# A change to a kernel

A Trainium2 kernel in Tile for eight cores. Each change is traced through the code before it is run; then its result is given, and at the end why.

## The inputs

From the reference program:

~~~python
kernel_name = 'mk_conv_attn_hybrid_d2_conv_nhwc256_r2_bd814d'
~~~

The reference program's inputs, by name, type and shape, before any split over the cores:

~~~text
x: bfloat16 [4, 32, 32, 128]
L0_conv_Wq: bfloat16 [128, 128]
L0_conv_Wk: bfloat16 [128, 128]
L0_conv_Wv: bfloat16 [128, 128]
L0_conv_w_lr: bfloat16 [128]
L0_conv_w_forget: bfloat16 [128]
L0_conv_w_eta: bfloat16 [128]
L0_conv_w1_0: bfloat16 [128, 256]
L0_conv_w2_0: bfloat16 [256, 128]
L0_conv_w1_1: bfloat16 [128, 256]
L0_conv_w2_1: bfloat16 [256, 128]
L1_attn_Wt: bfloat16 [128, 32]
L1_attn_Wx: bfloat16 [128, 32]
L1_attn_bh: bfloat16 [32]
L1_attn_Wa: bfloat16 [32, 1]
L1_attn_ba: bfloat16 [1]
L1_ffn_Wr: bfloat16 [128, 8]
L1_ffn_br: bfloat16 [8]
L1_ffn_ln_g: bfloat16 [8, 128]
L1_ffn_ln_b: bfloat16 [8, 128]
L1_ffn_W1: bfloat16 [8, 128, 512]
L1_ffn_b1: bfloat16 [8, 512]
L1_ffn_W2: bfloat16 [8, 512, 128]
L1_ffn_b2: bfloat16 [8, 128]
~~~

## The kernel

This version passes the check below. Parts that the changes do not touch are left out, as marked.

~~~python
import math
import ml_dtypes
import numpy as np
import concourse.bass as bass
from concourse import mybir
AF = mybir.ActivationFunctionType
ALU = mybir.AluOpType
AX = mybir.AxisListType
BF = mybir.dt.bfloat16
F32 = mybir.dt.float32
PSUM = bass.MemoryType.PSUM
GC1 = math.sqrt(2.0 / math.pi)
GA = 0.044715
NT = 32
# ... lines 15 to 17 left out
def _consts():
# ... lines 19 to 30 left out
    band = ((p[:, None] <= s[None, :]) & (s[None, :] <= p[:, None] + 31)).astype(np.float32)
# ... lines 32 to 41 left out
def kernel(tc, ins, outs):
    nc = tc.nc
    pe, ve, ac, gp, sp = nc.tensor, nc.vector, nc.scalar, nc.gpsimd, nc.sync
    half = nc.partition_id() % 2
    half_ve = half
# ... lines 47 to 53 stand in the diff
        n = in_.shape[0]
        if e not in ph_:
            ph_[e] = cst.tile([128, 8], F32, name="pw%d" % len(ph_))
            gp.memset(ph_[e][:], e)
        if pre is not None:
            ve.tensor_scalar(out, in_, pre[0], None, pre[1])
            in_ = out
        gp.tensor_tensor(out, in_, ph_[e][0:n, 0 : in_.shape[1]], ALU.pow)
    def mm(out, lhsT, rhs, start, stop, skip=False):
        return pe.matmul(out, lhsT, rhs, start=start, stop=stop, skip_group_check=skip)
    with tc.tile_pool(name="cst", bufs=1) as cst:
        eyef = cst.tile([128, 128], F32, name="eyef")
        eyeb = cst.tile([128, 128], BF, name="eyeb")
        band = cst.tile([128, 160], BF, name="band")
# ... lines 68 to 74 stand in the diff
        wq = cst.tile([128, 128], BF, name="wq")
        wv = cst.tile([128, 128], BF, name="wv")
        w10 = cst.tile([128, 256], BF, name="w10")
        a_w = cst.tile([128, 2, 128], BF, name="a_w")
# ... lines 79 to 81 left out
        dum = cst.tile([1, 4], F32, name="dum")
        ve.memset(dum[:], 0.0)
        ac.activation(dum[0:1, 0:1], dum[0:1, 1:2], AF.Gelu_apprx_tanh)
        sp.dma_start(out=xall[:, 0:4, :], in_=xv[:, 0:4, :])
        ac.dma_start(out=xall[:, 4:8, :], in_=xv[:, 4:8, :])
        gp.dma_start(out=eyeb[:], in_=cb_d[:, 0:128])
        sp.dma_start(out=g4[:], in_=cf_d[:, 0:128])
        ac.dma_start(out=wkx[:, 0:128], in_=ins["L0_conv_Wk"][:, :])
        for i, n in enumerate(("L0_conv_w_lr", "L0_conv_w_forget", "L0_conv_w_eta")):
            (sp, ac, gp)[i].dma_start(out=wkx[:, 128 + i : 129 + i], in_=ins[n].rearrange("(a b) -> a b", b=1))
        sp.dma_start(out=lg[:].rearrange("p a b -> p (a b)"), in_=cf_d[:, 128:640])
        ac.dma_start(out=wv[:], in_=ins["L0_conv_Wv"][:, :])
        sp.dma_start(out=ind[:].rearrange("p a b -> p (a b)"), in_=cf_d[:, 640:896])
        sp.dma_start(out=w10[:], in_=ins["L0_conv_w1_0"][:, :])
        sp.dma_start(out=a_w[:], in_=ins["L0_conv_w2_0"].rearrange("(c p) d -> p c d", p=128))
# ... lines 97 to 103 stand in the diff
        bh4 = cst.tile([128, 1], BF, name="bh4")
        wabd = cst.tile([128, 4], BF, name="wabd")
        w1 = cst.tile([128, 8, 512], BF, name="w1")
        w2 = cst.tile([128, 8, 4, 128], BF, name="w2")
        wr_b = cst.tile([128, 8], BF, name="wr_b")
        br_b = cst.tile([1, 8], BF, name="br_b")
        lngb = cst.tile([8, 2, 128], BF, name="lngb")
        b1r = cst.tile([32, 128], BF, name="b1r")
        b2r = cst.tile([8, 128], BF, name="b2r")
        onesr = cst.tile([1, 128], BF, name="onesr")
        gp.memset(wabd[:], 0.0)
        gp.memset(onesr[:], 1.0)
        loads = []
        ld = lambda o, i: loads.append((o, i))
        ld(xwin[:, 1:4, :], xf[bass.ds(half * 512 + 112, 384), :].rearrange("(g p) c -> p g c", p=128))
        ld(xwin[0:16, 0, :], xf[bass.ds(half * 496, 16), :])
        ld(xwin[16:128, 0, :], xf[bass.ds(half * 512, 112), :])
        ld(xwin[0:16, 4, :], xf[bass.ds(half * 512 + 496, 16), :])
        ld(xwin[16:32, 4, :], xf[bass.ds(half * 496 + 512, 16), :])
        ld(wq[:], ins["L0_conv_Wq"][:, :])
        ld(lngb[:, 0, :], ins["L1_ffn_ln_g"][:, :])
        ld(lngb[:, 1, :], ins["L1_ffn_ln_b"][:, :])
        ld(b1r[:], ins["L1_ffn_b1"].rearrange("e (c p) -> (e c) p", p=128))
# ... lines 127 to 133 stand in the diff
            ld(bh4[32 * g : 32 * g + 32, :], ins["L1_attn_bh"].rearrange("(a b) -> a b", b=1))
            ld(wabd[32 * g : 32 * g + 32, g : g + 1], ins["L1_attn_Wa"][:, :])
        ld(wr_b[:], ins["L1_ffn_Wr"][:, :])
        ld(br_b[:], ins["L1_ffn_br"].rearrange("(a b) -> a b", a=1))
        ld(b2r[:], ins["L1_ffn_b2"][:, :])
        for o, i in loads[0:6]:
            sp.dma_start(out=o, in_=i)
        del loads[0:6]
        for e in range(8):
            ld(w1[:, e, :], ins["L1_ffn_W1"][e, :, :])
            ld(w2[:, e, :, :], ins["L1_ffn_W2"][e, :, :].rearrange("(c p) d -> p c d", p=128))
# ... lines 145 to 149 left out
        gnsb = cst.tile([128, 2], F32, name="gnsb")
        coef = lambda n, w=32: cst.tile([128, w], F32, name=n)
        sT, omf, eta, bt, b2, rb, rb2, soe, ooe = (coef(n) for n in ("sT", "omf", "eta", "bt", "b2", "rb", "rb2", "soe", "ooe"))
        al, bpre = coef("al", 33), coef("bpre", 33)
        kbT = cst.tile([128, 1024], BF, name="kbT")
# ... lines 155 to 161 stand in the diff
        bT = cst.tile([128, 8], BF, name="bT")
        ks31 = cst.tile([64, 128], BF, name="ks31")
        qtok = cst.tile([128, 5, 128], BF, name="qtok")
        v32 = lambda t: t[:].rearrange("p (t i) -> p t i", i=32)
        bc = lambda c, a, n: c[:, a : a + n, None].to_broadcast([128, n, 32])
        with tc.tile_pool(name="su", bufs=1) as su, tc.tile_pool(name="sups", bufs=1, space=PSUM) as sups:
            st = su.tile([128, 2, 6], F32, name="st")
# ... lines 169 to 175 left out
            mv = su.tile([128, 2], F32, name="mv")
# ... lines 177 to 281 left out
            wn = [128, 128, 128, 128, 32]
# ... lines 283 to 305 left out
        ET = mybir.EngineType
        with (
            tc.tile_pool(name="sc", bufs=1) as sc,
            tc.tile_pool(name="scps", bufs=1, space=PSUM) as scps,
            tc.manual_schedule(engines={ET.PE, ET.Activation, ET.DVE, ET.Pool}),
        ):
            gc = sc.tile([128, 8, 1024], BF, name="gc")
            hist = sc.tile([128, 8, 256], BF, name="hist")
            def tk(shape):
                return scps.tile(shape, F32, name="tk", tag="tk", bufs=3)
# ... lines 316 to 350 left out
            A, B, D = a_w[:], b_w[:], d_w[:]
# ... lines 352 to 363 left out
            def pa_prefetch(pa, t):
# ... lines 365 to 369 left out
                for j in range(nh):
                    rows = 32 * ((t - 2) % 4 + 1) if j == nh - 1 else 128
# ... lines 372 to 375 left out
            def st_(shape, name, dt=BF, bufs=2):
                return sc.tile(shape, dt, name=name, tag=name, bufs=bufs)
# ... lines 378 to 388 left out
            U = {"A": flat(A), "B": B, "D": flat(D)}
            us = sc.tile([128, 256], F32, name="us", tag="us", bufs=2)
            ve.tensor_scalar(us[:], U["D"], ooe[:, 0:1], None, ALU.mult)
            vD = None
            for t in range(NT):
                tok = slice(32 * t, 32 * t + 32)
                last = t == NT - 1
                rs_ = (t + 1) % 8 == 0
# ... lines 397 to 402 left out
                p1 = scps.tile([128, 32], F32, name="ph", tag="ph", bufs=1)
# ... lines 404 to 406 left out
                h1 = st_([128, 32], "h1")
# ... lines 408 to 416 left out
                if last:
# ... lines 418 to 421 left out
                    fpre = sc.tile([128, 256], F32, name="fpre")
# ... lines 423 to 434 left out
                g1 = st_([128, 64], "g1")
# ... lines 436 to 441 left out
                p2 = scps.tile([128, 32], F32, name="ph", tag="ph", bufs=1)
# ... lines 443 to 475 left out
                p3 = scps.tile([128, 32], F32, name="ph", tag="ph", bufs=1)
# ... lines 477 to 503 left out
                td = tk([32, 128])
                mm(td[:], dh1[:], eyeb[:], True, True)
                dh1t = st_([32, 128], "dh1t")
                ac.activation(dh1t[:], td[:], AF.Copy)
                da0 = st_([64, 128], "da0", BF, 4)
                ve.tensor_tensor(da0[:], pd0[:], d0t[:], ALU.mult)
                for o, i in loads[2 * t : 2 * t + 2] if t < NT - 1 else loads[2 * t :]:
                    sp.dma_start(out=o, in_=i)
                for c in range(0 if last else 2):
                    sp.dma_start(
                        out=hist[32 * (t % 4) : 32 * (t % 4) + 32, t // 4, 128 * c : 128 * c + 128],
# ... lines 515 to 526 stand in the diff
                    mm(pgd[:, 128 * c : 128 * c + 128], gdh[:, 128 * c : 128 * c + 128], gdh[:, 256:384], True, True)
                for f in pre[len(pre) - late :] if late else []:
                    f()
# ... lines 530 to 552 stand in the diff
                tail = {}
                if not last:
                    if vD is None:
                        nvD = vds
                    else:
                        nvD = st_([128, 256], "vD", F32)
                        gp.tensor_tensor(nvD[:], vD[:], vds[:], ALU.add)
                    if rs_:
                        sc_ = st_([128, 256], "vD", F32)
                        gp.tensor_scalar(sc_[:], nvD[:], bpre[:, t + 1 : t + 2], 0.0, ALU.mult, ALU.add)
                        nvD = sc_
                    vD = nvD
                    us = st_([128, 256], "us", F32)
                    gp.tensor_scalar(us[:], new["D"][:], ooe[:, t + 1 : t + 2], 0.0, ALU.mult, ALU.add)
                    gp.tensor_tensor(us[:], us[:], vD[:], ALU.add)
                    for f in pool_extra[0:1]:
                        f()
                    del pool_extra[0:1]
                    if t == 10:
                        gp.tensor_tensor(ks[:], ktok[:], cc_[:, :, 31:32].to_broadcast([128, 8, 128]), ALU.mult)
                        for c in range(2):
                            sp.dma_start(out=ks31[32 * c : 32 * c + 32, :], in_=ks[96:128, 7, :])
                    hold = {}
                    def tr(p, n, i, new=new):
                        for c in range(2):
                            mm(p[:, 256 * i + 128 * c : 256 * i + 128 * c + 128], new[n][:, 128 * c : 128 * c + 128], eyeb[:], True, True)
                    DT = st_([128, 256], "DT")
                    def Dtr(hold=hold, tr=tr):
                        hold["D"] = tk([128, 256])
                        tr(hold["D"], "D", 0)
                    def DTc(DT=DT, hold=hold, t=t, rs_=rs_):
                        if rs_:
                            ac.activation(DT[:], hold["D"][:], AF.Copy)
                        else:
                            ac.activation(DT[:], hold["D"][:], AF.Copy, scale=b2[:, t + 1 : t + 2])
# ... lines 588 to 590 left out
                    def Btr(tr=tr, hold=hold):
                        tr(hold["p"], "B", 1)
                    ABn = st_([128, 2, 256], "ABT")
                    def ABTc(ABn=ABn, hold=hold):
                        ac.activation(ABn[:].rearrange("p a b -> p (a b)"), hold["p"][:], AF.Copy)
# ... lines 596 to 599 left out
                        npiece += 1
                    pa = npa
                U = new
# ... lines 603 to 668 stand in the diff
                    mm(p[:], W[:, 128 * c : 128 * c + 128], src[:, a:b], True, True)
                    ac.activation(g[:, c, a:b], p[:], AF.Gelu_apprx_tanh)
            return g
# ... lines 672 to 745 stand in the diff
        def hadd(eng, r0, n):
            dst = sub_ap(H, r0 * (R + 1), [[R + 1, n], [32, 5], [1, 32]])
# ... lines 748 to 899 stand in the diff
~~~

## The check

Each version is built for the chip and then run in the instruction-level simulator with its race detector on. The run must end, and the outputs must be finite and agree with the reference within bounds. A version can fail by a data race, a semaphore race, a deadlock, NaN or inf, wrong values, a read of memory that it has not written, or a refusal by the build. The simulator fills memory that was never written with NaN and refuses most reads of bytes that still belong to an earlier tile. Tile gives a tile its slot at its first write; tiles of one tag take their slots in the order in which the code first writes them, while other ready work may be reordered; a deadlock over slots is found when the kernel is built.

## Change 1, to the kernel above

~~~diff
--- before.py
+++ after.py
@@ -47,7 +47,7 @@
     cf_np, cb_np, mk_np = _consts()
     cf_d = nc.inline_tensor(cf_np, "constf")
     cb_d = nc.inline_tensor(cb_np, "constb")
-    mk_d = nc.inline_tensor(mk_np, "constm")
+    mk_d = nc.inline_tensor(mk_np.astype(ml_dtypes.bfloat16), "constm")
     xf = ins["x"].rearrange("b h w c -> (b h w) c")
     ph_ = {}
     def powr(out, in_, pre, e):
@@ -68,7 +68,7 @@
         g4 = cst.tile([128, 128], F32, name="g4")
         lg = cst.tile([128, 4, 128], F32, name="lg")
         ind = cst.tile([128, 8, 32], F32, name="ind")
-        maskt = cst.tile([128, 32, 4], F32, name="maskt")
+        maskt = cst.tile([128, 32, 4], BF, name="maskt")
         xall = cst.tile([128, 8, 128], BF, name="xall")
         xv = xf.rearrange("(j p) c -> p j c", p=128)
         wkx = cst.tile([128, 131], BF, name="wkx")
@@ -97,7 +97,8 @@
         sp.dma_start(out=b_w[:], in_=ins["L0_conv_w1_1"][:, :])
         sp.dma_start(out=d_w[:], in_=ins["L0_conv_w2_1"].rearrange("(c p) d -> p c d", p=128))
         gp.memset(glp[:], 0.0)
-        xown = cst.tile([128, 4, 128], BF, name="xown")
+        xown = cst.tile([128, 2, 2, 128], BF, name="xown")
+        xnat = cst.tile([128, 4, 128], BF, name="xnat")
         xwin = cst.tile([128, 5, 128], BF, name="xwin")
         wt4 = cst.tile([128, 32], BF, name="wt4")
         wx4 = cst.tile([128, 32], BF, name="wx4")
@@ -127,7 +128,9 @@
         ld(eyef[:], cf_d[:, 896:1024])
         ld(band[:], cb_d[:, 128:288])
         ld(maskt[:].rearrange("p a b -> p (a b)"), mk_d[bass.ds(half, 1), :, :].rearrange("a p f -> (a p) f"))
-        ld(xown[:], xf[bass.ds(half * 512, 512), :].rearrange("(p g) c -> p g c", g=4))
+        ld(xnat[:], xf[bass.ds(half * 512, 512), :].rearrange("(g p) c -> p g c", p=128))
+        for h in range(2):
+            ld(xown[:, h, :, :], xf[bass.ds(half * 512 + 256 * h, 256), :].rearrange("(p g) c -> p g c", g=2))
         ld(wt4[:], ins["L1_attn_Wt"][:, :])
         ld(wx4[:], ins["L1_attn_Wx"][:, :])
         for g in range(4):
@@ -155,7 +158,7 @@
         kvbT = cst.tile([128, 1024], BF, name="kvbT")
         cc_ = cst.tile([128, 8, 32], F32, name="cc")
         c2 = cst.tile([128, 8, 32], F32, name="c2")
-        fw = cst.tile([128, 4, 256], BF, name="fw")
+        mine = [cst.tile([128, 2, 128], BF, name="mine%d" % i) for i in range(2)]
         fws = cst.tile([128, 4, 256], BF, name="fws")
         w1g = cst.tile([128, 8, 512], BF, name="w1g")
         gT = cst.tile([128, 8], F32, name="gT")
@@ -515,12 +518,16 @@
                         in_=da0[32 * c : 32 * c + 32, :],
                     )
                 new = {n: st_([128, 256], "w" + n) for n in "ABD"}
+                hc = bass.ds(half * 128, 128)
                 def upd(v, name):
                     w = new[name]
+                    if last:
+                        i = "0ABD".index(name)
+                        ve.scalar_tensor_tensor(w[:, 0:128], U[name][:, hc], ooe[:, t : t + 1], v[:, hc], ALU.mult, ALU.add)
+                        ve.tensor_scalar(mine[i // 2][:, i % 2, :], w[:, 0:128], bpre[:, 32:33], None, ALU.mult)
+                        return
                     ve.scalar_tensor_tensor(w[:], U[name], ooe[:, t : t + 1], v, ALU.mult, ALU.add)
-                    if last:
-                        ve.tensor_scalar(fw[:, 1 + "AB".index(name), :], w[:], bpre[:, 32:33], None, ALU.mult)
-                    elif rs_:
+                    if rs_:
                         ve.tensor_scalar(w[:], w[:], bpre[:, t + 1 : t + 2], None, ALU.mult)
                 pgd = tk([128, 256])
                 for c in range(2):
@@ -530,23 +537,25 @@
                 for c in range(2):
                     mm(vA[:, 128 * c : 128 * c + 128], g0t[:, 128 * c : 128 * c + 128], dh1t[:], t == 0 and c == 0, False, True)
                 upd(vA, "A")
-                vds = st_([128, 256], "vds", F32)
-                ac.activation(vds[:], pgd[:], AF.Copy)
-                gp.tensor_tensor(new["D"][:], us[:], vds[:], ALU.add)
-                if last:
-                    gp.tensor_scalar(fw[:, 3, :], new["D"][:], bpre[:, 32:33], 0.0, ALU.mult, ALU.add)
-                elif rs_:
+                if not last:
+                    vds = st_([128, 256], "vds", F32)
+                    ac.activation(vds[:], pgd[:], AF.Copy)
+                    gp.tensor_tensor(new["D"][:], us[:], vds[:], ALU.add)
+                if rs_ and not last:
                     gp.tensor_scalar(new["D"][:], new["D"][:], bpre[:, t + 1 : t + 2], 0.0, ALU.mult, ALU.add)
                 if last:
+                    pfl = tk([128, 256])
                     for c in range(2):
-                        pfl = tk([128, 128])
-                        mm(pfl[:], ks31[32 * c : 32 * c + 32, :], da0[32 * c : 32 * c + 32, :], True, True)
-                        cs = slice(128 * c, 128 * c + 128)
-                        ve.tensor_tensor(fw[:, 0, cs], fpre[:, cs], pfl[:], ALU.add)
+                        mm(pfl[:, 128 * c : 128 * c + 128], ks31[32 * c : 32 * c + 32, :], da0[32 * c : 32 * c + 32, :], True, True)
+                    ve.tensor_tensor(mine[0][:, 0, :], fpre[:, hc], pfl[:, hc], ALU.add)
                 if not last:
                     mm(npa[:], da0[:], glp[:, t + 1].rearrange("p a b -> p (a b)"), False, True, True)
                 mm(vB, gdh[:, 384:512], hd[:], t == 0, False, True)
                 upd(vB, "B")
+                if last:
+                    wD = new["D"]
+                    ve.tensor_tensor(wD[:, 0:128], us[:, hc], pgd[:, hc], ALU.add)
+                    ve.tensor_scalar(mine[1][:, 1, :], wD[:, 0:128], bpre[:, 32:33], None, ALU.mult)
                 if rs_ and not last:
                     for v in (vA, vB):
                         ac.activation(v, v, AF.Copy, scale=bpre[:, t + 1 : t + 2])
@@ -603,66 +612,94 @@
         rest(tc, nc, locals())
 def rest(tc, nc, L):
     pe, ve, ac, gp, sp = nc.tensor, nc.vector, nc.scalar, nc.gpsimd, nc.sync
+    ET = mybir.EngineType
     powr = L["powr"]
     mm, ins, outs, cst = L["mm"], L["ins"], L["outs"], L["cst"]
-    eyeb, eyef, fw, fws, gnsb = L["eyeb"], L["eyef"], L["fw"], L["fws"], L["gnsb"]
-    xown, xwin, wq = L["xown"], L["xwin"], L["wq"]
+    eyeb, eyef, mine, fws = L["eyeb"], L["eyef"], L["mine"], L["fws"]
+    xown, xnat, xwin = L["xown"], L["xnat"], L["xwin"]
+    w1, w1g, w2, gT, bT, dum = L["w1"], L["w1g"], L["w2"], L["gT"], L["bT"], L["dum"]
     NW = 544
-    with tc.tile_pool(name="r", bufs=1) as r, tc.tile_pool(name="rps", bufs=1, space=PSUM) as rps:
+    wn = [128, 128, 128, 128, 32]
+    f3 = lambda t: t.rearrange("p a b -> p (a b)")
+    with (
+        tc.tile_pool(name="r", bufs=1) as r,
+        tc.tile_pool(name="rps", bufs=1, space=PSUM) as rps,
+        tc.manual_schedule(engines={ET.PE}),
+    ):
         big = lambda shape=(128, 512), dt=F32: rps.tile(list(shape), dt, name="big", tag="big", bufs=4)
-        acc_ = lambda shape=(128, 512), dt=F32: rps.tile(list(shape), dt, name="acc_", tag="acc_", bufs=4)
-        f3 = lambda t: t.rearrange("p a b -> p (a b)")
-        mine = r.tile([128, 512], BF, name="mine")
-        every = r.tile([128, 8, 512], BF, name="every")
-        ve.tensor_copy(mine[:], f3(fw[:])[:, bass.ds(L["half_ve"] * 512, 512)])
-        wn = [128, 128, 128, 128, 32]
-        qtok = L["qtok"]
-        lngb, b1r, w1, w1g, gT, bT = L["lngb"], L["b1r"], L["w1"], L["w1g"], L["gT"], L["bT"]
+        acc_ = lambda shape=(128, 512), dt=F32: rps.tile(list(shape), dt, name="acc_", tag="acc_", bufs=3)
+        one = lambda shape=(128, 512), dt=F32: rps.tile(list(shape), dt, name="one", tag="one", bufs=1)
+        sb = lambda shape, name, dt=F32: r.tile(shape, dt, name=name)
+        every = [sb([128, 8, 2, 128], "every%d" % i, BF) for i in range(2)]
+        with tc.collective(replica_groups=[list(range(8))], shared_outs=[every[0][:], every[1][:]], sems=2) as col:
+            for i in range(2):
+                col.remote_dma_broadcast_einops(
+                    every[i][:].rearrange("p r a b -> p r (a b)"),
+                    f3(mine[i][:]),
+                    remote_sem=col.sems[i],
+                    repeat="R p f -> S p R f",
+                )
+            for i in range(2):
+                col.wait_inc(col.sems[i], 16, acquire=[every[i][:]])
         pgb = big([128, 2, 8], BF)
         for i in range(2):
-            pe.transpose(pgb[:, i, :], lngb[:, i, :], eyeb[0:8, 0:8])
+            pe.transpose(pgb[:, i, :], L["lngb"][:, i, :], eyeb[0:8, 0:8])
         ve.tensor_copy(gT[:], pgb[:, 0, :])
         ve.tensor_copy(bT[:], pgb[:, 1, :])
-        pb1 = big([128, 32], BF)
-        pe.transpose(pb1[:], b1r[:], eyeb[0:32, 0:32])
-        b1s = r.tile([128, 32], F32, name="b1s")
-        ve.tensor_copy(b1s[:], pb1[:])
         pqT = big([128, 1024], BF)
         for w in range(5):
             n = wn[w]
-            pe.transpose(pqT[:, 128 * w : 128 * w + n], qtok[0:n, w, :], eyeb[0:n, 0:n])
-        qT = r.tile([128, NW], BF, name="qT")
+            pe.transpose(pqT[:, 128 * w : 128 * w + n], L["qtok"][0:n, w, :], eyeb[0:n, 0:n])
+        qT = sb([128, NW], "qT", BF)
         ac.activation(qT[:], pqT[:, 0:NW], AF.Copy)
+        pb1 = big([128, 32], BF)
+        pe.transpose(pb1[:], L["b1r"][:], eyeb[0:32, 0:32])
+        b1s = sb([128, 32], "b1s")
+        ve.tensor_copy(b1s[:], pb1[:])
+        pbr = big([128, 8])
+        mm(pbr[:], L["onesr"][:], L["br_b"][:], True, True)
+        brs = sb([128, 8], "brs")
+        ve.tensor_copy(brs[:], pbr[:])
+        qeye = sb([128, 128], "qeye", BF)
+        ve.tensor_scalar(qeye[:], eyeb[:], 0.25, None, ALU.mult)
+        pXa = one([128, 2, 128])
+        pXb = acc_([128, 3, 128])
+        pN = [acc_([128, 2, 128]) for _ in range(2)]
+        pX = [pXa[:, 0, :], pXa[:, 1, :], pXb[:, 0, :], pXb[:, 1, :], pXb[0:32, 2, :]]
+        for w in range(5):
+            n = wn[w]
+            mm(pX[w], eyeb[0:n, 0:n], xwin[0:n, w, :], w in (0, 2), False, True)
+        for g in range(4):
+            mm(pN[g // 2][:, g % 2, :], eyeb[:], xnat[:, g, :], g % 2 == 0, False, True)
+        pbb = big([128, 32])
+        for e in range(8):
+            for c in range(4):
+                mm(pbb[:, 4 * e + c : 4 * e + c + 1], w1[:, e, 128 * c : 128 * c + 128], bT[:, e : e + 1], True, True)
+        b1f = sb([128, 32], "b1f")
+        ve.tensor_tensor(b1f[:], pbb[:], b1s[:], ALU.add)
         for e in range(8):
             ve.tensor_scalar(w1g[:, e, :], w1[:, e, :], gT[:, e : e + 1], None, ALU.mult)
-        wrf = r.tile([128, 8], F32, name="wrf")
+        wrf = sb([128, 8], "wrf")
         gp.tensor_copy(wrf[:], L["wr_b"][:])
-        pbr = big([128, 8])
-        mm(pbr[:], L["onesr"][:], L["br_b"][:], True, True)
-        brs = r.tile([128, 8], F32, name="brs")
-        ve.tensor_copy(brs[:], pbr[:])
-        qp = r.tile([128, 192], BF, name="qp")
+        qp = sb([128, 192], "qp", BF)
         gp.memset(qp[:], 0.0)
-        mv = r.tile([128, 5, 2], F32, name="mv2")
-        ve.memset(mv[:], 1.0)
-        qeye = r.tile([128, 128], BF, name="qeye")
-        ve.tensor_scalar(qeye[:], eyeb[:], 0.25, None, ALU.mult)
-        with tc.collective(replica_groups=[list(range(8))], shared_outs=[every[:]], sems=1) as col:
-            (recv,) = col.sems
-            col.remote_dma_broadcast_einops(every[:], mine[:], remote_sem=recv, repeat="R p f -> S p R f")
-            col.wait_inc(recv, 16, acquire=[every[:]])
+        mv = sb([128, 5, 2], "mv2")
+        gp.memset(mv[:], 1.0)
+        warm = big()
+        for i in range(8):
+            mm(warm[:], eyeb[:], w1[:, i % 8, :], True, True)
         def mean(i, eng):
-            pm = big([128, 256])
+            pm = big([128, 2, 128])
             for b in range(4):
-                mm(pm[:], qeye[:], every[:, 2 * b + i // 2, 256 * (i % 2) : 256 * (i % 2) + 256], b == 0, b == 3)
+                mm(pm[:], qeye[:], every[i // 2][:, 2 * b : 2 * b + 2, i % 2, :], b == 0, b == 3)
             if eng is ac:
-                ac.activation(fws[:, i, :], pm[:], AF.Copy)
+                ac.activation(fws[:, i, :], f3(pm[:]), AF.Copy)
             else:
-                ve.tensor_copy(fws[:, i, :], pm[:])
+                ve.tensor_copy(fws[:, i, :], f3(pm[:]))
             return fws[:, i, :]
         splits = [(0, 272), (272, 544)]
         def mlp_up(W, src, name):
-            g = r.tile([128, 2, NW], BF, name=name)
+            g = sb([128, 2, NW], name, BF)
             for a, b in splits:
                 for c in range(2):
                     p = big([128, 272])
@@ -672,74 +709,74 @@
         W10 = mean(0, ac)
         A = mean(1, ve)
         g0 = mlp_up(W10, qT, "mg0")
-        B = mean(2, ve)
-        h1 = r.tile([128, NW], BF, name="mh1")
+        h1 = sb([128, NW], "mh1", BF)
+        ph = []
         for a, b in splits:
             p = big([128, 272])
             mm(p[:], eyeb[:], qT[:, a:b], True, False)
+            ph.append(p)
+        B = mean(2, ve)
+        for (a, b), p in zip(splits, ph):
             for c in range(2):
                 mm(p[:], A[:, 128 * c : 128 * c + 128], g0[:, c, a:b], False, c == 1)
             ve.tensor_copy(h1[:, a:b], p[:])
         D = mean(3, ve)
         g1 = mlp_up(B, h1, "mg1")
-        dum = L["dum"]
         ac.activation(dum[0:1, 0:1], g1[0:1, 1, NW - 1 : NW], AF.Exp)
-        pX = acc_([128, 4, 128])
-        pX4 = acc_([32, 128])
-        pO = [acc_([128, 2, 128]) for _ in range(2)]
-        def tok_sum(dst, a, n, lhs_x, x_in, first, close):
-            mm(dst, lhs_x, x_in, first, False, True)
-            mm(dst, h1[:, a], eyeb[:], False, False, True)
+        wcol = [slice(128 * w, 128 * w + wn[w]) for w in range(5)]
+        ncol = [slice(16 + 128 * g, 144 + 128 * g) for g in range(4)]
+        for w in range(5):
+            mm(pX[w], h1[:, wcol[w]], eyeb[:], False, False, True)
+        for g in range(4):
+            mm(pN[g // 2][:, g % 2, :], h1[:, ncol[g]], eyeb[:], False, False, True)
+        dcol = lambda c: D[:, 128 * c : 128 * c + 128]
+        for w in range(5):
             for c in range(2):
-                mm(dst, g1[:, c, a], D[:, 128 * c : 128 * c + 128], False, close and c == 1, True)
-        for w in range(5):
-            n = wn[w]
-            dst = pX[:, w, :] if w < 4 else pX4[:]
-            tok_sum(dst, slice(128 * w, 128 * w + n), n, eyeb[0:n, 0:n], xwin[0:n, w, :], w in (0, 4), True)
+                mm(pX[w], g1[:, c, wcol[w]], dcol(c), False, c == 1, True)
         for g in range(4):
-            tok_sum(pO[g // 2][:, g % 2, :], slice(16 + g, 528, 4), 128, eyeb[:], xown[:, g, :], g % 2 == 0, False)
-        xlw = r.tile([128, 5, 128], BF, name="xlw")
-        st = r.tile([128, 5, 6], F32, name="st2")
-        rsd = r.tile([128, 5], F32, name="rsd")
-        nmr = r.tile([128, 5], F32, name="nmr")
-        pxl = big([128, 1024], BF)
-        for w in range(5):
-            n = wn[w]
-            src = pX[:, w, :] if w < 4 else pX4[:]
-            ve.bn_stats(st[0:n, w, :], src)
-        for w in range(5):
-            ve.bn_aggr(mv[0 : wn[w], w, :], st[0 : wn[w], w, :])
-        powr(rsd[:], f3(mv[:, :, 1:2]), (1e-5, ALU.add), -0.5)
-        ve.scalar_tensor_tensor(nmr[:], f3(mv[:, :, 0:1]), -1.0, rsd[:], ALU.mult, ALU.mult)
-        for w in range(5):
-            n = wn[w]
-            src = pX[:, w, :] if w < 4 else pX4[:]
-            if w in (1, 3):
-                ac.activation(xlw[0:n, w, :], src, AF.Identity, bias=nmr[0:n, w : w + 1], scale=rsd[0:n, w : w + 1])
+            for c in range(2):
+                mm(pN[g // 2][:, g % 2, :], g1[:, c, ncol[g]], dcol(c), False, False, True)
+        xlw = sb([128, 5, 128], "xlw", BF)
+        st = sb([128, 5, 6], "st2")
+        rsd = sb([128, 5], "rsd")
+        nmr = sb([128, 5], "nmr")
+        xlT = sb([128, NW], "xlT", BF)
+        for ws in ((0, 1), (2, 3, 4)):
+            for w in ws:
+                ve.bn_stats(st[0 : wn[w], w, :], pX[w])
+            for w in ws:
+                ve.bn_aggr(mv[0 : wn[w], w, :], st[0 : wn[w], w, :])
+            s = slice(ws[0], ws[-1] + 1)
+            powr(rsd[:, s], f3(mv[:, s, 1:2]), (1e-5, ALU.add), -0.5)
+        for ws in ((0, 1), (2, 3, 4)):
+            s = slice(ws[0], ws[-1] + 1)
+            ve.scalar_tensor_tensor(nmr[:, s], f3(mv[:, s, 0:1]), -1.0, rsd[:, s], ALU.mult, ALU.mult)
+            pxl = big([128, 1024], BF)
+            for w in ws:
+                n = wn[w]
+                if w in (1, 3):
+                    ac.activation(xlw[0:n, w, :], pX[w], AF.Identity, bias=nmr[0:n, w : w + 1], scale=rsd[0:n, w : w + 1])
+                else:
+                    ve.tensor_scalar(xlw[0:n, w, :], pX[w], mv[0:n, w, 0:1], rsd[0:n, w : w + 1], ALU.subtract, ALU.mult)
+                pe.transpose(pxl[:, 128 * w : 128 * w + n], xlw[0:n, w, :], eyeb[0:n, 0:n])
+            if ws[0] == 0:
+                ac.activation(xlT[:, 0:256], pxl[:, 0:256], AF.Copy)
             else:
-                ve.tensor_scalar(xlw[0:n, w, :], src, mv[0:n, w, 0:1], rsd[0:n, w : w + 1], ALU.subtract, ALU.mult)
-            pe.transpose(pxl[:, 128 * w : 128 * w + n], xlw[0:n, w, :], eyeb[0:n, 0:n])
-        xlT = r.tile([128, NW], BF, name="xlT")
-        ac.activation(xlT[:, 0:272], pxl[:, 0:272], AF.Copy)
-        ve.tensor_copy(xlT[:, 272:NW], pxl[:, 272:NW])
-        pbb = big([128, 32])
-        for e in range(8):
-            for c in range(4):
-                mm(pbb[:, 4 * e + c : 4 * e + c + 1], w1[:, e, 128 * c : 128 * c + 128], bT[:, e : e + 1], True, True)
-        b1f = r.tile([128, 32], F32, name="b1f")
-        ve.tensor_tensor(b1f[:], pbb[:], b1s[:], ALU.add)
+                ve.tensor_copy(xlT[:, 256:NW], pxl[:, 256:NW])
         pqa = big([128, 128])
         pka = big([128, 160])
         for g in range(4):
             mm(pqa[32 * g : 32 * g + 32, :], L["wt4"][:], xlT[:, 16 + 128 * g : 144 + 128 * g], True, True)
+        for g in range(4):
             mm(pka[32 * g : 32 * g + 32, :], L["wx4"][:], xlT[:, 128 * g : 128 * g + 160], True, True)
-        kk = r.tile([128, 160], BF, name="kk")
+        kk = sb([128, 160], "kk", BF)
         ve.tensor_scalar(qp[:, 31:159], pqa[:], L["bh4"][:, 0:1], None, ALU.add)
         ac.activation(kk[:], pka[:], AF.Copy)
         R = 192
-        H = r.tile([128, 32, R], BF, name="H")
-        T = r.tile([128, 32, 128], BF, name="T")
+        H = sb([128, 32, R], "H", BF)
+        T = sb([128, 32, 128], "T", BF)
         pe_ = big([128, 32, 4])
+        mm(f3(pe_[:]), eyeb[:], f3(L["maskt"][:]), True, False, True)
         def sub_ap(t, off, dims):
             a = t[:]
             return bass.AP(a.tensor, a.offset + off, [list(a.ap[0])] + dims)
@@ -748,152 +785,195 @@
             i0 = sub_ap(qp, r0, [[1, n], [32, 5], [1, 32]])
             i1 = sub_ap(kk, r0, [[1, n], [32, 5], [0, 32]])
             eng.tensor_tensor(dst, i0, i1, ALU.add)
-        with tc.manual_schedule(engines={mybir.EngineType.PE}):
-            for r0, n, eng in ((0, 2, ve), (2, 2, ve), (4, 4, ve), (8, 4, gp), (12, 4, ve), (16, 4, ve), (20, 4, gp), (24, 4, ve), (28, 4, ve)):
+        with tc.manual_schedule(engines={ET.Activation}):
+            for r0, n, eng in ((0, 2, ve), (2, 2, ve), (4, 4, gp), (8, 4, ve), (12, 4, ve), (16, 4, gp), (20, 4, ve), (24, 4, gp), (28, 4, ve)):
                 hadd(eng, r0, n)
                 ac.activation(T[:, r0 : r0 + n, :], H[:, r0 : r0 + n, 31:159], AF.Tanh)
                 for q in range(r0, r0 + n):
-                    mm(pe_[:, q, :], T[:, q, :], L["wabd"][:], True, True)
-            warm = big()
-            for _ in range(10):
-                mm(warm[:, 0:256], eyeb[:], T[:, 30:32, :].rearrange("p a b -> p (a b)"), True, True)
-            em = r.tile([128, 32, 4], F32, name="em")
-            ve.tensor_tensor(f3(em[:]), f3(pe_[:]), f3(L["maskt"][:]), ALU.add)
-            mx = r.tile([128, 4], F32, name="mx")
-            ve.reduce_max(mx[:], em[:].rearrange("p r g -> p g r"), AX.X)
-            ve.tensor_tensor(em[:], em[:], mx[:, None, :].to_broadcast([128, 32, 4]), ALU.subtract)
-            exs = r.tile([128, 32, 4], F32, name="exs")
-            ac.activation(f3(exs[:]), f3(em[:]), AF.Exp)
-            ac.activation(dum[0:1, 1:2], exs[0:1, 0, 0:1], AF.Gelu)
-            sm = r.tile([128, 4], F32, name="sm")
-            ve.reduce_sum(sm[:], exs[:].rearrange("p r g -> p g r"), AX.X)
-            rsm = r.tile([128, 4], F32, name="rsm")
-            ve.reciprocal(rsm[:], sm[:])
-            aw = r.tile([128, 4, 32], BF, name="aw")
-            ve.tensor_tensor(aw[:], exs[:].rearrange("p r g -> p g r"), rsm[:, :, None].to_broadcast([128, 4, 32]), ALU.mult)
-            st3 = r.tile([128, 4, 6], F32, name="st3")
-            mv3 = r.tile([128, 4, 2], F32, name="mv3")
-            bandv = L["band"][:].rearrange("p (a b) -> p a b", b=32)
-            for h in range(2):
-                ad = r.tile([128, 2, 5, 32], BF, name="ad", tag="ad", bufs=2)
-                ve.tensor_tensor(
-                    ad[:],
-                    aw[:, 2 * h : 2 * h + 2, None, :].to_broadcast([128, 2, 5, 32]),
-                    bandv[:, None, :, :].to_broadcast([128, 2, 5, 32]),
-                    ALU.mult,
-                )
-                adf = ad[:].rearrange("p g a b -> p g (a b)")
-                pat = big([128, 2, 128], BF)
-                pat2 = big([32, 2, 128], BF)
-                for g in range(2):
-                    pe.transpose(pat[:, g, :], adf[:, g, 0:128], eyeb[:])
-                    pe.transpose(pat2[:, g, :], adf[:, g, 128:160], eyeb[:])
-                at = r.tile([128, 2, 128], BF, name="at", tag="at", bufs=2)
-                at2 = r.tile([32, 2, 128], BF, name="at2", tag="at2", bufs=2)
-                ac.activation(at[:], pat[:], AF.Copy)
-                ve.tensor_copy(at2[:], pat2[:])
-                for G in range(4):
-                    for g in range(2):
-                        w = 2 * h + g
-                        dst = pO[G // 2][32 * w : 32 * w + 32, G % 2, :]
-                        mm(dst, at[:, g, G::4], xlw[:, w, :], False, False, True)
-                        mm(dst, at2[:, g, G::4], xlw[0:32, w + 1, :], False, True, True)
-            warm = big()
-            for _ in range(12):
-                mm(warm[:, 0:256], eyeb[:], at[:].rearrange("p a b -> p (a b)"), True, True)
-            for G in range(4):
-                ve.bn_stats(st3[:, G, :], pO[G // 2][:, G % 2, :])
-            for G in range(4):
+                    mm(pe_[:, q, :], T[:, q, :], L["wabd"][:], False, q == 31, True)
+        pP = one([128, 4, 128])
+        pcol = [slice(16 + 256 * (i // 2) + i % 2, 16 + 256 * (i // 2) + 256, 2) for i in range(4)]
+        for i in range(4):
+            mm(pP[:, i, :], eyeb[:], xown[:, i // 2, i % 2, :], i == 0, False, True)
+            mm(pP[:, i, :], h1[:, pcol[i]], eyeb[:], False, False, True)
+            for c in range(2):
+                mm(pP[:, i, :], g1[:, c, pcol[i]], dcol(c), False, False, True)
+        mx = sb([128, 4], "mx")
+        ve.reduce_max(mx[:], pe_[:].rearrange("p r g -> p g r"), AX.X)
+        em = sb([128, 32, 4], "em")
+        ve.tensor_tensor(em[:], pe_[:], mx[:, None, :].to_broadcast([128, 32, 4]), ALU.subtract)
+        exs = sb([128, 32, 4], "exs")
+        ac.activation(f3(exs[:]), f3(em[:]), AF.Exp)
+        ac.activation(dum[0:1, 1:2], exs[0:1, 0, 0:1], AF.Gelu)
+        sm = sb([128, 4], "sm")
+        ve.reduce_sum(sm[:], exs[:].rearrange("p r g -> p g r"), AX.X)
+        rsm = sb([128, 4], "rsm")
+        ve.reciprocal(rsm[:], sm[:])
+        bandv = L["band"][:].rearrange("p (a b) -> p a b", b=32)
+        ats = []
+        for g in range(4):
+            ad = sb([128, 5, 32], "ad%d" % g, BF)
+            ve.scalar_tensor_tensor(
+                ad[:], exs[:, None, :, g].to_broadcast([128, 5, 32]), rsm[:, g : g + 1], bandv, ALU.mult, ALU.mult
+            )
+            pat = big([128, 128], BF)
+            pat2 = big([32, 128], BF)
+            pe.transpose(pat[:], f3(ad[:])[:, 0:128], eyeb[:])
+            pe.transpose(pat2[:], f3(ad[:])[:, 128:160], eyeb[:])
+            at = sb([128, 128], "at%d" % g, BF)
+            at2 = sb([32, 128], "at2%d" % g, BF)
+            ac.activation(at[:], pat[:], AF.Copy)
+            ve.tensor_copy(at2[:], pat2[:])
+            ats.append((at, at2))
+            if g:
+                attend(mm, pN, ats, xlw, g - 1)
+        attend(mm, pN, ats, xlw, 3)
+        st3 = sb([128, 4, 6], "st3")
+        mv3 = sb([128, 4, 2], "mv3")
+        r12 = sb([128, 4], "r12")
+        r1 = sb([128, 4], "r1")
+        t12 = sb([128, 4], "t12")
+        ir2 = sb([128, 4], "ir2")
+        nm3 = sb([128, 4], "nm3")
+        for h in range(2):
+            s = slice(2 * h, 2 * h + 2)
+            for G in (2 * h, 2 * h + 1):
+                ve.bn_stats(st3[:, G, :], pN[h][:, G % 2, :])
+            for G in (2 * h, 2 * h + 1):
                 ve.bn_aggr(mv3[:, G, :], st3[:, G, :])
-            var = f3(mv3[:, :, 1:2])
-            r12 = r.tile([128, 4], F32, name="r12")
-            r1 = r.tile([128, 4], F32, name="r1")
-            t12 = r.tile([128, 4], F32, name="t12")
-            ir2 = r.tile([128, 4], F32, name="ir2")
-            ve.tensor_scalar(t12[:], var, 1.0 + 1e-5, 1e-10, ALU.mult, ALU.add)
-            powr(r12[:], t12[:], None, -0.5)
-            powr(r1[:], var, (1e-5, ALU.add), -0.5)
-            ve.tensor_tensor(ir2[:], t12[:], r12[:], ALU.mult)
-            xn = r.tile([128, 4, 128], F32, name="xn")
-            x3 = r.tile([128, 4, 128], F32, name="x3")
-            xnTb = r.tile([128, 512], BF, name="xnTb")
-            xnTf = r.tile([128, 512], F32, name="xnTf")
-            for h in range(2):
-                pxn = big([128, 256])
-                for g in range(2):
-                    G = 2 * h + g
-                    ve.tensor_scalar(xn[:, G, :], pO[h][:, g, :], mv3[:, G, 0:1], r12[:, G : G + 1], ALU.subtract, ALU.mult)
-                    pe.transpose(pxn[:, 128 * g : 128 * g + 128], xn[:, G, :], eyef[:])
-                ac.activation(xnTb[:, 256 * h : 256 * h + 256], pxn[:], AF.Copy)
-                ve.tensor_copy(xnTf[:, 256 * h : 256 * h + 256], pxn[:])
-            for h in range(2):
-                ve.tensor_copy(x3[:, 2 * h : 2 * h + 2, :], pO[h][:])
-            ve.tensor_tensor(ir2[:], ir2[:], r1[:], ALU.mult)
-            w2 = L["w2"]
-            acc = x3
-            omine = [r.tile([128, 2, 128], BF, name="omine%d" % i) for i in range(2)]
-            we = r.tile([128, 4, 8], F32, name="we")
-            def up(e, c):
-                p = big([128, 512])
-                mm(p[:], w1g[:, e, 128 * c : 128 * c + 128], xnTb[:], True, True)
-                h = r.tile([128, 512], BF, name="h", tag="h", bufs=8)
-                ac.activation(h[:], p[:], AF.Gelu, bias=b1f[:, 4 * e + c : 4 * e + c + 1])
-                return h
-            with tc.manual_schedule(engines={mybir.EngineType.Activation}):
-                hs = [up(0, c) for c in range(4)]
-                plg = acc_([128, 4, 8])
-                for g in range(4):
-                    mm(plg[:, g, :], xnTf[:, 128 * g : 128 * g + 128], wrf[:], True, True)
-                lo = r.tile([128, 4, 8], F32, name="lo")
-                ve.tensor_tensor(lo[:], plg[:], ir2[:, :, None].to_broadcast([128, 4, 8]), ALU.mult)
-                ve.tensor_tensor(lo[:], lo[:], brs[:, None, :].to_broadcast([128, 4, 8]), ALU.add)
-                m8 = r.tile([128, 4, 8], F32, name="m8")
-                for g in range(4):
-                    ve.max(m8[:, g, :], lo[:, g, :])
-                mid = r.tile([128, 4], F32, name="mid")
-                ve.tensor_tensor(mid[:], f3(m8[:, :, 0:1]), f3(m8[:, :, 1:2]), ALU.add)
-                u = r.tile([128, 4, 8], F32, name="u")
-                ve.scalar_tensor_tensor(u[:], mid[:, :, None].to_broadcast([128, 4, 8]), -0.5, lo[:], ALU.mult, ALU.add)
-                sel = r.tile([128, 4, 8], F32, name="sel")
-                ve.tensor_tensor(sel[:], lo[:], m8[:, :, 1:2].to_broadcast([128, 4, 8]), ALU.is_ge)
-                weT = r.tile([8, 512], BF, name="weT")
+            ve.tensor_scalar(t12[:, s], f3(mv3[:, s, 1:2]), 1.0 + 1e-5, 1e-10, ALU.mult, ALU.add)
+            powr(r12[:, s], t12[:, s], None, -0.5)
+        for w in range(4):
+            for g in range(2):
+                dst = pP[64 * (w % 2) : 64 * (w % 2) + 64, 2 * (w // 2) + g, :]
+                mm(dst, ats[w][0][:, g::2], xlw[:, w, :], False, False, True)
+                mm(dst, ats[w][1][:, g::2], xlw[0:32, w + 1, :], False, False, True)
+        xn = sb([128, 4, 128], "xn")
+        xnTb = sb([128, 512], "xnTb", BF)
+        xnTf = sb([128, 512], "xnTf")
+        for h in range(2):
+            s = slice(2 * h, 2 * h + 2)
+            pxn = big([128, 256])
+            ve.scalar_tensor_tensor(nm3[:, s], f3(mv3[:, s, 0:1]), -1.0, r12[:, s], ALU.mult, ALU.mult)
+            for g in range(2):
+                G = 2 * h + g
+                if g == 1:
+                    ac.activation(xn[:, G, :], pN[h][:, g, :], AF.Identity, bias=nm3[:, G : G + 1], scale=r12[:, G : G + 1])
+                else:
+                    ve.tensor_scalar(xn[:, G, :], pN[h][:, g, :], mv3[:, G, 0:1], r12[:, G : G + 1], ALU.subtract, ALU.mult)
+                pe.transpose(pxn[:, 128 * g : 128 * g + 128], xn[:, G, :], eyef[:])
+            ac.activation(xnTb[:, 256 * h : 256 * h + 256], pxn[:], AF.Copy)
+            ve.tensor_copy(xnTf[:, 256 * h : 256 * h + 256], pxn[:])
+        powr(r1[:], f3(mv3[:, :, 1:2]), (1e-5, ALU.add), -0.5)
+        ve.tensor_tensor(ir2[:], t12[:], r12[:], ALU.mult)
+        ve.tensor_tensor(ir2[:], ir2[:], r1[:], ALU.mult)
+        omine = [sb([128, 2, 128], "omine%d" % i, BF) for i in range(2)]
+        allo = [sb([128, 8, 256], "allo%d" % i, BF) for i in range(2)]
+        of = outs[0].rearrange("b h w c -> (b h w c)").rearrange("(r h p f) -> h p r f", r=8, h=2, p=128)
+        weP = sb([128, 4, 8], "weP")
+        parts = [(0, 384), (384, 512)]
+        rows = [[slice(0, 128), slice(0, 128), slice(0, 64), slice(0, 64)], [None, None, slice(64, 128), slice(64, 128)]]
+        def up(k, e, c):
+            a, b = parts[k]
+            p = big([128, 512])
+            mm(p[:, 0 : b - a], w1g[:, e, 128 * c : 128 * c + 128], xnTb[:, a:b], True, True)
+            h = r.tile([128, b - a], BF, name="h", tag="h%d" % k, bufs=8)
+            ac.activation(h[:], p[:, 0 : b - a], AF.Gelu, bias=b1f[:, 4 * e + c : 4 * e + c + 1])
+            return h
+        def down(k, e, c, h, po):
+            first = c == 0
+            for i in range(4):
+                rw = rows[k][i]
+                if rw is None:
+                    continue
+                cols = slice(256 * (i // 2) + i % 2, 256 * (i // 2) + 256, 2) if k == 0 and i < 2 else slice(i % 2 + (256 if k == 0 else 0), None, 2)
+                mm(po[rw, i, :], h[:, cols], w2[:, e, c, :], first and i == (0, 2)[k], c == 3, True)
+        with tc.manual_schedule(engines={ET.Activation}):
+            hs = [up(0, 0, c) for c in range(4)]
+            plg = acc_([128, 4, 8])
+            for g in range(4):
+                mm(plg[:, g, :], xnTf[:, 128 * g : 128 * g + 128], wrf[:], True, True)
+            lo = sb([128, 4, 8], "lo")
+            ve.tensor_tensor(lo[:], plg[:], ir2[:, :, None].to_broadcast([128, 4, 8]), ALU.mult)
+            ve.tensor_tensor(lo[:], lo[:], brs[:, None, :].to_broadcast([128, 4, 8]), ALU.add)
+            m8 = sb([128, 4, 8], "m8")
+            for g in range(4):
+                ve.max(m8[:, g, :], lo[:, g, :])
+            mid = sb([128, 4], "mid")
+            ve.tensor_tensor(mid[:], f3(m8[:, :, 0:1]), f3(m8[:, :, 1:2]), ALU.add)
+            u = sb([128, 4, 8], "u")
+            ve.scalar_tensor_tensor(u[:], mid[:, :, None].to_broadcast([128, 4, 8]), -0.5, lo[:], ALU.mult, ALU.add)
+            sel = sb([128, 4, 8], "sel")
+            ve.tensor_tensor(sel[:], lo[:], m8[:, :, 1:2].to_broadcast([128, 4, 8]), ALU.is_ge)
+            we = sb([128, 4, 8], "we")
+            weTf = sb([8, 512], "weTf")
+            weT = sb([8, 512], "weT", BF)
+            acc = None
+            accB = None
+            for k in range(2):
                 for e in range(8):
                     nhs = []
                     po = acc_([128, 4, 128])
                     for c in range(4):
                         if e < 7:
-                            nhs.append(up(e + 1, c))
-                        if e == 0 and c == 1:
+                            nhs.append(up(k, e + 1, c))
+                        elif k == 0:
+                            nhs.append(up(1, 0, c))
+                        if k == 0 and e == 0 and c == 3:
                             ac.activation(f3(u[:]), f3(u[:]), AF.Tanh)
                             ve.tensor_scalar(u[:], u[:], 0.5, 0.5, ALU.mult, ALU.add)
                             ve.tensor_tensor(we[:], u[:], sel[:], ALU.mult)
-                        for g in range(4):
-                            mm(po[:, g, :], hs[c][:, 128 * g : 128 * g + 128], w2[:, e, c, :], c == 0 and g == 0, c == 3, True)
-                    if e == 1:
-                        pwt = acc_([8, 512])
-                        for g in range(4):
-                            mm(pwt[:, 128 * g : 128 * g + 128], we[:, g, :], eyef[:], True, True)
-                        ve.tensor_copy(weT[:], pwt[:])
-                    if e == 2:
-                        pb2 = acc_([128, 4, 128])
-                        for g in range(4):
-                            mm(pb2[:, g, :], weT[:, 128 * g : 128 * g + 128], L["b2r"][:], True, True)
+                        down(k, e, c, hs[c], po)
+                        if k == 0 and e == 1 and c == 1:
+                            pwt = big([8, 512])
+                            for g in range(4):
+                                mm(pwt[:, 128 * g : 128 * g + 128], we[:, g, :], eyef[:], True, True)
+                            ve.tensor_copy(weTf[:], pwt[:])
+                            ve.tensor_copy(weT[:], weTf[:])
+                        if k == 0 and e == 1 and c == 3:
+                            pwp = big([128, 4, 8])
+                            for i in range(4):
+                                cols = slice(256 * (i // 2) + i % 2, 256 * (i // 2) + 256, 2)
+                                mm(pwp[:, i, :], weTf[:, cols], eyef[0:8, 0:8], True, True)
+                            ve.tensor_copy(weP[:], pwp[:])
+                    if k == 0 and e == 2:
+                        for i in range(4):
+                            cols = slice(256 * (i // 2) + i % 2, 256 * (i // 2) + 256, 2)
+                            mm(pP[:, i, :], weT[:, cols], L["b2r"][:], False, True, True)
                         na = r.tile([128, 4, 128], F32, name="acc", tag="acc", bufs=2)
-                        ve.tensor_tensor(na[:], pb2[:], acc[:], ALU.add)
+                        ve.tensor_tensor(na[:, 0:2, :], pP[:, 0:2, :], acc[:, 0:2, :], ALU.add)
+                        ve.tensor_tensor(na[0:64, 2:4, :], pP[0:64, 2:4, :], acc[0:64, 2:4, :], ALU.add)
+                        accB = sb([128, 4, 128], "accB")
+                        ve.tensor_copy(accB[64:128, 2:4, :], pP[64:128, 2:4, :])
                         acc = na
                     nacc = r.tile([128, 4, 128], F32, name="acc", tag="acc", bufs=2)
-                    for g in range(4):
-                        dst = omine[g // 2][:, g % 2, :] if e == 7 else nacc[:, g, :]
-                        ve.scalar_tensor_tensor(dst, po[:, g, :], we[:, g, e : e + 1], acc[:, g, :], ALU.mult, ALU.add)
+                    for i in range(4):
+                        rw = rows[k][i]
+                        if rw is None:
+                            continue
+                        dst = omine[i // 2][rw, i % 2, :] if e == 7 else nacc[rw, i, :]
+                        if acc is None:
+                            ve.tensor_scalar(dst, po[rw, i, :], weP[rw, i, e : e + 1], None, ALU.mult)
+                        else:
+                            ve.scalar_tensor_tensor(dst, po[rw, i, :], weP[rw, i, e : e + 1], acc[rw, i, :], ALU.mult, ALU.add)
                     acc = nacc
                     hs = nhs
-        allo = [r.tile([128, 8, 256], BF, name="allo%d" % i) for i in range(2)]
-        of = outs[0].rearrange("b h w c -> (b h w c)").rearrange("(r p f) -> p r f", r=8, p=128)
-        with tc.collective(replica_groups=[list(range(8))], shared_outs=[allo[0][:], allo[1][:]], sems=2) as col:
-            for i in range(2):
-                col.remote_dma_broadcast_einops(allo[i][:], f3(omine[i][:]), remote_sem=col.sems[i], repeat="R p f -> S p R f")
-            for i in range(2):
-                col.wait_inc(col.sems[i], 16, acquire=[allo[i][:]])
-        for i in range(2):
-            for k, eng in ((0, sp), (1, ac)):
-                eng.dma_start(out=of[:, 4 * k : 4 * k + 4, 256 * i : 256 * i + 256], in_=allo[i][:, 4 * k : 4 * k + 4, :])
+                acc = accB
+                spans = [[(0, slice(0, 128)), (1, slice(0, 64))], [(1, slice(64, 128))]][k]
+                touched = [allo[i][rw, :, :] for i, rw in spans]
+                with tc.collective(replica_groups=[list(range(8))], shared_outs=touched, sems=1) as col:
+                    for i, rw in spans:
+                        col.remote_dma_broadcast_einops(
+                            allo[i][rw, :, :], f3(omine[i][rw, :, :]), remote_sem=col.sems[0], repeat="R p f -> S p R f"
+                        )
+                    col.wait_inc(col.sems[0], 16 * len(spans), acquire=touched)
+                for i, rw in spans:
+                    if k == 0:
+                        sp.dma_start(out=of[i, rw, :, :], in_=allo[i][rw, :, :])
+                    else:
+                        for j in range(2):
+                            sp.dma_start(out=of[i, rw, 4 * j : 4 * j + 4, :], in_=allo[i][rw, 4 * j : 4 * j + 4, :])
+def attend(mm, pN, ats, xlw, w):
+    dst = pN[w // 2][:, w % 2, :]
+    mm(dst, ats[w][0][:], xlw[:, w, :], False, False, True)
+    mm(dst, ats[w][1][:], xlw[0:32, w + 1, :], False, True, True)
~~~

### Trace

1. Hunks, in order.
- `mk_d` and `maskt` become bf16.
- `xown` becomes [128,2,2,128], and `xnat` [128,4,128] is new. Their loads change, adding two DMAs.
- `fw` goes, and two `mine` tiles [128,2,128] replace it.
- In the last scan trip `upd` works on 128 columns at `hc`. `pfl` is one `tk` tile, D is finished on VectorE, and `vds` exists only for earlier trips.
- `rest` now has manual PE order, tags `big` 4, `acc_` 3 and `one` 1, two `every` tiles, two semaphores, and token sums opened early in `pXa`, `pXb` and `pN`.
- The mask enters `pe_` through a matmul, and `pP` holds a parity layout.
- The expert loop runs twice, over tokens 0:384 and 384:512, with `weP`, `accB`, and one collective per part.

2. Mask and loads. `maskt` is bf16 on both sides, so the DMA from `sp` casts nothing. The Trainium skill ties casts to the GpSimd queue only. The mask's values are in lines left out. `xown[:, h]` takes row 256h + 2p + g, and `xnat` takes row 128g + p. The first six loads are unchanged, since the new ones are appended after them. The last trip drains `loads[2 * t :]`, so no load is lost.

3. The last trip, t = 31. Does `mine` hold the right columns? `"0ABD".index("A")` is 1, giving `mine[0][:, 1, :]`. B is 2, giving `mine[1][:, 0, :]`, and D goes to `mine[1][:, 1, :]`. Matrix 0 goes to `mine[0][:, 0, :]`. All four are written, with columns half*128 to half*128+128. `U` is the dict of tiles by then, so `U[name][:, hc]` slices a tile. Each VectorE instruction has at most one PSUM input (`v`, `pgd` or `pfl`). In `tk` with 3 slots, `td`, `pgd` and `pfl` fit together, and `td` is already read by the `dh1t` copy. `vds` is read later only under `if not last`. This closes.

4. First exchange. `mean(i)` reads `every[i // 2][:, 2 * b : 2 * b + 2, i % 2, :]`. For i = 1, b = 2 that is ranks 4 and 5, matrix A, halves 0 and 1, which is [128,2,128] into `pm` of the same shape. Each semaphore takes one broadcast and is waited for at 16, as in the old single broadcast. The layout agrees with `mine`.

5. PSUM in `rest`: 4 + 3 + 1 = 8 banks. Does a manual PE order block on slots? `pXb` and the two `pN` fill `acc_`. `plg` is the fourth and needs `pXb`, whose last readers are the `xlw` instructions, all earlier. `po` for e=0 needs `pN[0]`, freed by the `xn` reads, and e=1 needs `pN[1]`. `pP` waits for `pXa`, freed by `xlw` w=0,1. For `big`, `ph` holds two while `mean(2)` takes a third. No cycle appears here.

6. Accumulate bits. In `pXa`, w=0 has start and w=1 does not, so w=1 finds clear bits and overwrites. `pXb` starts at w=2, and w=3 and w=4 follow. `pN` starts at each even g, and `pP` at i=0. `pe_` is started over all 128 columns by the mask matmul, so the later `start=False` matmuls add to it. In `down`, k=0 starts at i=0 over 128 rows. k=1 starts at i=2 on rows 64:128, which clears quadrants 2 and 3. Sound.

7. Parity layout. `pcol[1]` is 17 to 271 by 2, 128 columns. For w=3, g=1 the output is rows 64:128 of `pP[:, 3, :]`, tokens 384+2j+1, and `ats[3][0][:, 1::2]` has 64 columns. In `down` at k=0, i=3, the columns are 257 to 383 by 2, 64 of them, into rows 0:64. At k=1 there are 64 columns into rows 64:128. All consistent.

8. LayerNorm pieces. `powr` on `rsd[:, 0:2]` and `rsd[:, 2:5]` reads `mv`, which `gp.memset(mv[:], 1.0)` covers for the rows above 32 of w=4. `nmr` reads both after writing. The names `at0`..`at3` and `at20`..`at23` do not collide.

9. The expert loop by hand. Question: who writes `weP` before its first read? It is made by `weP = sb([128, 4, 8], "weP")`, with no memset.
- k=0, e=0: `po` is allocated. For c = 0..3 the loop runs `up(0, 1, c)` and `down(0, 0, c, hs[c], po)`. At c=3, `ve.tensor_tensor(we[:], u[:], sel[:], ALU.mult)` writes `we`, not `weP`. The `pwt` and `pwp` branches ask for `e == 1` and are skipped.
- After the c loop, still at e=0, `acc is None` holds, so `ve.tensor_scalar(dst, po[rw, i, :], weP[rw, i, e : e + 1], None, ALU.mult)` is issued for i = 0..3, reading `weP[:, i, 0:1]`.
- k=0, e=1: at c=1 `pwt`, `weTf` and `weT` are written. At c=3 comes `ve.tensor_copy(weP[:], pwp[:])`, the only write to `weP` in the code.

10. Could reordering save it? The read at e=0 stands before the only write in the traced program. A later write is therefore ordered after that read as a write-after-read, and can never feed it. The old code read `we[:, g, e : e + 1]`, which was written at e=0, c=1, before use. The new code moved the read to `weP` and placed the producer one expert later. The scalar operand of expert 0 thus comes from bytes that nothing has written. No branch or schedule avoids it, and it happens on every core.

11. What follows that read. The simulator fills unwritten memory with NaN, so if the access itself were let through, expert 0's weighted term would be NaN in `nacc`, pass into `acc` and reach `omine`. The tile also has no slot at that point, since a slot comes with the first write. Either way the first event is the unwritten read itself.

12. Remaining places. At e=2 `na` covers rows 0:128 of i=0,1 and rows 0:64 of i=2,3, and `accB` covers rows 64:128. k=1 starts from `accB` with `weP` by then written. The final collectives wait for 16 per broadcast, 32 for k=0, on one semaphore whose full count needs both broadcasts. Whether a 64-partition broadcast also increments by 16 in total is not in the printed lines and the Trainium skill does not say. It would be met after the `weP` read in any case.

13. Weighing. One certain fault is found: the read of `weP` at k=0, e=0 before its only write at k=0, e=1, c=3. It is met ahead of the possible doubt about the 64-partition increments. The forecast is a failure as a read of memory never written, with NaN in the output as the second reading of the same fault.

Verdict before the run: it reads memory that it has not written, or goes out of bounds (chance of passing: 3 in 100).

### Result

The version failed with a data race.

~~~text
concourse.bass_interp.WorkerRaceCondition: Worker process crashed during simulation: 1 (exit code 1), 2 (exit code 1), 3 (exit code 1), 4 (exit code 1), 5 (exit code 1), 6 (exit code 1), 7 (exit code 1), 8 (exit code 1)
Worker 1 raised bass_rust.PsumBankConflict: PSUM bank conflict (core 0): PE WRITE(tk_4815) and the earlier PE WRITE(tk_4815) both use PSUM bank 1, partitions 0-31, and nothing orders them: the earlier instruction is PE instruction #3407 and engine PE is only synchronized with PE instructions through #3397. PSUM collision: two Tensor Engine matmuls from different row tiles (stationary operands at SBUF partitions 0 and 32, tiling mode 32x128) write the same PSUM bank quadrant (partitions 0-127 and 0-127) without ordering. The PE array runs different row tiles of one tiling mode concurrently; on  [cut]
Prior Instruction I-4816 :  PE Matmult wait:S[DVE_88]>=534 out=[dt.float32@tk_4815_set:[[256, 128], [1, 128]]] in=[dt.bfloat16@da0_4803_set:[[128, 32], [1, 128]], dt.bfloat16@ks31_189_set:[[128, 32], [1, 128]]] start_tensor_calc=True stop_tensor_calc=True tile_size=(32, 128) tile_position=(0, 0) ldweights=False  layer=timed_kernel
Current Instruction I-4817 :  PE Matmult out=[dt.float32@tk_4815_set+128:[[256, 128], [1, 128]]] in=[dt.bfloat16@da0_4803_set+4096:[[128, 32], [1, 128]], dt.bfloat16@ks31_189_set+4096:[[128, 32], [1, 128]]] start_tensor_calc=True stop_tensor_calc=True tile_size=(32, 128) tile_position=(32, 0) ldweights=False  update:S[PE_88]+=2 layer=timed_kernel
Prior Instruction Traceback:
File "kernel.py", line 549, in kernel
mm(pfl[:, 128 * c : 128 * c + 128], ks31[32 * c : 32 * c + 32, :], da0[32 * c : 32 * c + 32, :], True, True)
File "kernel.py", line 63, in mm
return pe.matmul(out, lhsT, rhs, start=start, stop=stop, skip_group_check=skip)
F
~~~

## Trying a fix

PE writes I-4816 and I-4817 meet in bank 1 of `tk_4815`, columns 0:128 and 128:256. They are the `pfl` matmuls for c = 0 and 1, whose stationary rows start at 0 and 32 in tiling mode 32x128. The message is cut after that explanation. The line `pfl = tk([128, 256])` put both row tiles into one bank, where queue order does not separate them. The old loop gave each its own tile. This repair gives each row tile its own tile again and must still pick `hc` at run time: two sums into `fpre`, then one copy. The same run would next meet step 9's fault: expert 0 scales by `weP`, written only at expert 1. Both transposes of `we` therefore move to expert 0, c == 3, directly after `we` is computed.

~~~diff
--- before.py
+++ after.py
@@ -545,8 +545,10 @@
                     gp.tensor_scalar(new["D"][:], new["D"][:], bpre[:, t + 1 : t + 2], 0.0, ALU.mult, ALU.add)
                 if last:
-                    pfl = tk([128, 256])
                     for c in range(2):
-                        mm(pfl[:, 128 * c : 128 * c + 128], ks31[32 * c : 32 * c + 32, :], da0[32 * c : 32 * c + 32, :], True, True)
-                    ve.tensor_tensor(mine[0][:, 0, :], fpre[:, hc], pfl[:, hc], ALU.add)
+                        pfl = tk([128, 128])
+                        mm(pfl[:], ks31[32 * c : 32 * c + 32, :], da0[32 * c : 32 * c + 32, :], True, True)
+                        cs = slice(128 * c, 128 * c + 128)
+                        ve.tensor_tensor(fpre[:, cs], fpre[:, cs], pfl[:], ALU.add)
+                    ve.tensor_copy(mine[0][:, 0, :], fpre[:, hc])
                 if not last:
                     mm(npa[:], da0[:], glp[:, t + 1].rearrange("p a b -> p (a b)"), False, True, True)
@@ -925,5 +927,5 @@
                             ve.tensor_tensor(we[:], u[:], sel[:], ALU.mult)
                         down(k, e, c, hs[c], po)
-                        if k == 0 and e == 1 and c == 1:
+                        if k == 0 and e == 0 and c == 3:
                             pwt = big([8, 512])
                             for g in range(4):
@@ -931,5 +933,5 @@
                             ve.tensor_copy(weTf[:], pwt[:])
                             ve.tensor_copy(weT[:], weTf[:])
-                        if k == 0 and e == 1 and c == 3:
+                        if k == 0 and e == 0 and c == 3:
                             pwp = big([128, 4, 8])
                             for i in range(4):
~~~

Each row tile now writes its own bank, and `weP` is written before expert 0 reads it. While `pgd` stays live, the two `pfl` tiles need two more of the three `tk` slots, or one reused after its VectorE sum; `td` is already read. In the expert loop the Gelu readers of `big` precede the Tanh, so `pwt` can get a slot. The remaining risks are a left-out live `tk` tile, the part collectives and values never yet compared. A pass is more likely than not. Chance of passing: 72 in 100.

The patched version passed the check.

The run confirms that the patched version passes; it was not run on a chip. The patch cures the fault: each row tile writes its own PSUM tile, so the two are in different banks, or the second waits for the VectorE sum that reads the first. It gives up the single half-width sum: VectorE now adds both halves and then copies one. The transposes do not stand directly after `we` is computed, as the text above says: the `down` call of c == 3 comes between. They now stand at expert 0, so PE in manual order waits there for `we`, where the change had let further matmuls come first. No run tested the two `weP` edits alone.

## Why change 1 failed

The rule is in the message and on the Trainium skill's PSUM page: different row tiles of one tiling mode run concurrently and must not write one bank and quadrant together. Disjoint columns do not help, and Tile adds nothing to queue order between two TensorE writes into one tile such as these. Before the change each `c` had its own `tk([128, 128])`, and two live tiles never share a bank.

A chip is harmed too: the skill measured error 1004 for such writes at four or more fp32 columns, and here each has 128.

The trace in hindsight. Step 3 went wrong. It counted slots and engine inputs, then closed, without asking from which partitions the two `pfl` matmuls read. Step 6 went through the accumulate bits of the shared banks but left `pfl` out.

Steps 9 and 10 trace the read of `weP` before its only write correctly. No run showed that read: the scan comes first and the failing run stopped there, and the patched version moves the write ahead of it. Step 11 erred in calling it the first event, and step 13 in forecasting it as the failure. Step 11 also speaks of NaN and a missing slot; no run showed either, and the failing version did reach simulation.

Step 12's doubt closes: with `repeat=` each of 8 senders adds 2, so 16 per broadcast and 32 for two.

To carry over. When a change merges PSUM tiles that several matmuls write, check the start partition of each stationary operand: writes from different row tiles of one tiling mode into one bank and quadrant need ordering, whatever their columns.
